# A change to a kernel

A Trainium2 kernel in raw Bass. Each change is traced through the code before it is run; then its result is given, and at the end why.

## The inputs

From the reference program:

~~~python
kernel_name = 'mk_seq_preln_d1_jaxref_r4_775e1c'
~~~

The reference program's inputs, by name, type and shape:

~~~text
L0_attn_x: float32 [16, 512, 256]
L0_attn_alpha: float32 []
L0_attn_Wq: float32 [256, 256]
L0_attn_bq: float32 [256]
L0_attn_Wk: float32 [256, 256]
L0_attn_bk: float32 [256]
L0_attn_Wv: float32 [256, 256]
L0_attn_bv: float32 [256]
L0_attn_W_o: float32 [16, 16, 16]
L0_attn_Wfc: float32 [256, 256]
L0_attn_bfc: float32 [256]
L0_ffn_W1: float32 [8, 256, 512]
L0_ffn_b1: float32 [8, 512]
L0_ffn_W3: float32 [8, 256, 512]
L0_ffn_b3: float32 [8, 512]
L0_ffn_W2: float32 [8, 512, 256]
L0_ffn_b2: float32 [8, 256]
L0_ffn_Wg: float32 [256, 8]
L0_ffn_bg: float32 [8]
L0_ffn_Wf: float32 [256, 256]
L0_ffn_bf: float32 [256]
~~~

## The kernel

This version passes the check below. Parts that the changes do not touch are left out, as marked.

~~~python
import numpy as np
import concourse.bass as bass
from concourse import mybir
from contextlib import ExitStack
F32 = mybir.dt.float32
F16 = mybir.dt.float16
BF16 = mybir.dt.bfloat16
I32 = mybir.dt.int32
U32 = mybir.dt.uint32
U16 = mybir.dt.uint16
ALU = mybir.AluOpType
ACT = mybir.ActivationFunctionType
AX = mybir.AxisListType
P = 128
B, S, D, H, HD = 16, 512, 256, 16, 16
MAX_W, MIN_W = 120, 24
HALF_MAX = MAX_W // 2
NT = S // P
NC = D // P
PAIRS = H // 2
Q = 64
NK = S // Q
ROUNDS = 2 * NK
WIN = Q + 2 * HALF_MAX
MAX_LEAD = 3
VALUE_LAG = 2
# ... lines 27 to 39 stand in the diff
BOUND = 1.01 * float(np.sqrt(D * P))
W_TINY = 2.0 ** -30
X_SCALE = 2.0 ** 10
# ... lines 43 to 48 left out
N_MATS, MAT = 3, NC * HID
assert MAT == KC * D
def window(k):
    lo, hi = max(0, Q * k - HALF_MAX), min(S, Q * k + Q + HALF_MAX)
    return lo, hi, lo - (Q * k - HALF_MAX)
def exists(b):
    return 0 <= b < B
def wait(eng, sem, value):
# ... lines 57 to 67 stand in the diff
             7: ("R", -2, 0), 9: ("QK", 3, 1), 10: ("G", -1, 0), 11: ("G", -1, 1), 12: ("QK", 3, 2), 13: ("M", 1, 0),
             14: ("G", -1, 2), 15: ("QK", 3, 3)}
def shared_bank_jobs():
# ... lines 71 to 84 left out
def filled(eng, s_full, stage, b, k):
    if exists(b):
        bank, _, value = job(stage, b, k)
        eng.wait_ge(s_full[bank], value)
def taken(eng, s_free, stage, b, k):
    if exists(b):
        bank, _, value = job(stage, b, k)
        eng.wait_ge(s_free[bank], value)
# ... lines 93 to 98 left out
def loaded_expert(i):
    return (i + 1) // 2 if i % 2 and 0 <= (i + 1) // 2 < NE else None
def split_expert(i):
# ... lines 102 to 111 stand in the diff
            return ctx.enter_context(nc.sbuf_tensor(name, shape, dt))
        def sem(name):
            return ctx.enter_context(nc.semaphore(name))
# ... lines 115 to 143 left out
        s_w2 = [sem(f"s_w2in{p}") for p in range(2)]
        s_w2f = [sem(f"s_w2fst{p}") for p in range(2)]
        s_b2c = sem("s_b2c")
        s_b2, s_b2a, s_b2p, s_id, s_wt, s_wtc, s_wf, s_wfc, s_wcc, s_bias = (
            sem(n) for n in ("s_b2", "s_b2a", "s_b2p", "s_id", "s_wt", "s_wtc", "s_wfp", "s_wfc", "s_wcc", "s_bias"))
        s_ld, s_wo, s_wz, s_mag, s_all, s_iota, s_exp, s_exped, s_wc, s_flu = (
            sem(n) for n in ("s_ld", "s_wo", "s_wz", "s_mag", "s_all", "s_iota", "s_exp", "s_exped", "s_wc", "s_flu"))
# ... lines 151 to 153 left out
        def _(sp):
# ... lines 155 to 164 left out
            for n, dst in (("bfc", keep["bfc_row"]), ("bf", keep["bf_row"])):
                sp.dma_start(dst[:], io[n].rearrange("(a n) -> a n", a=1).to_broadcast([P, D])).then_inc(s_ld, 16)
            sp.dma_start(keep["bg_row"][:], io["bg"].rearrange("(a n) -> a n", a=1).to_broadcast([P, 8])).then_inc(s_ld, 16)
            sp.dma_start(keep["wg"][:], io["Wg"].rearrange("(c p) n -> p c n", p=P)).then_inc(s_ld, 16)
            sp.dma_start(last2[:], io["x"][:, S - 2:S, :]).then_inc(s_ld, 16)
            sp.dma_start(alpha[:], io["alpha"].to_broadcast([P, 1])).then_inc(s_ld, 16)
            for k in range(2):
                sp.dma_start(first2[:, k:k + 1], io["x"][0:1, S - 2 + k, 0:1].to_broadcast([P, 1])).then_inc(s_ld, 16)
            for k, n in enumerate(("b1", "b3")):
                sp.dma_start(keep["b13"][:, k, :, :], io[n].rearrange("e (m p) -> p e m", p=P), allow_slow_non_contiguous=True).then_inc(s_ld, 16)
# ... lines 175 to 183 left out
        def _(pool):
            nc.gpsimd.iota(dist_i[:], pattern=[[1, WIN]], base=-HALF_MAX, channel_multiplier=-1).then_inc(s_iota, 1)
            for name in ("ident", "ident_bf", "ident_h"):
# ... lines 187 to 193 stand in the diff
            pool.drain()
            nc.gpsimd.affine_select(out=keep["before_bf"][:], in_=keep["ones_bf"][:], compare_op=ALU.is_gt, fill=0.0,
                                    base=0, pattern=[[1, P]], channel_multiplier=-1)
            nc.gpsimd.tensor_copy(keep["expert_row"][:], expert_i[:])
            nc.gpsimd.tensor_copy(keep["token"][:], token_i[:])
            nc.gpsimd.tensor_scalar(keep["region_row"][:], expert_i[:], float(REGION), -float(REGION), ALU.mult, ALU.add)
            for name in ("ident", "ident_bf", "ident_h"):
                last = nc.gpsimd.affine_select(out=keep[name][:], in_=keep[name][:], compare_op=ALU.not_equal, fill=1.0,
# ... lines 202 to 206 left out
            nc.gpsimd.partition_all_reduce(mag_all[:], mag[:], P, bass.bass_isa.ReduceOp.max).then_inc(s_all, 1)
            pool.wait_ge(s_flu, 1)
            nc.gpsimd.partition_all_reduce(fluct_all[:], fluct[:], P, bass.bass_isa.ReduceOp.add).then_inc(s_all, 1)
        @block.scalar
        def _(act):
            def load_w2(e):
                act.dma_start(w2[e % 2][:], io["W2"][e].rearrange("(c p) d -> p c d", p=P)).then_inc(s_w2[e % 2], 16)
            def sigmoid_exp(k):
                act.wait_ge(s_exp, k + 1)
                nc.scalar.activation(sg[:, 4 * k + 1:4 * k + 2], sg[:, 4 * k:4 * k + 1], ACT.Exp, scale=-1.0).then_inc(s_exped, 1)
            load_w2(0)
            load_w2(1)
            def copy_transposed(e):
                act.wait_ge(s_wt, e + 1)
                nc.scalar.activation(w2_t[e % 2][:], p_w2t[:, e % 2], ACT.Copy).then_inc(s_wtc, 1)
# ... lines 222 to 224 left out
            for e in range(NE):
# ... lines 226 to 230 left out
                nc.scalar.activation(w2f[e % 2][:], p_w2f[:, e % 2], ACT.Copy).then_inc(s_wfc, 1)
# ... lines 232 to 247 left out
            def transposes(e):
                pe.wait_ge(s_w2[e % 2], 16 * (e // 2 + 1))
                for c in range(NC):
                    for k in range(KC):
                        last = nc.tensor.transpose(p_w2t[:, e % 2, c, P * k:P * k + P], w2[e % 2][:, k, P * c:P * c + P], keep["ident"][:])
                last.then_inc(s_wt, 1)
# ... lines 254 to 280 left out
        def _(dve):
# ... lines 282 to 290 left out
            nc.vector.tensor_copy(b2_all[:], b2_t[:, :, :, None].to_broadcast([P, NC, NE, P])).then_inc(s_b2a, 1)
# ... lines 292 to 298 left out
            for k in range(2):
                last = nc.vector.tensor_reduce(out=mag[:, M_BQ + k:M_BQ + k + 1], in_=b_cols[:, NC * k:NC * k + NC],
                                               axis=AX.X, op=ALU.max, apply_absolute_value=True)
            for k in range(2):
                last = nc.vector.tensor_reduce(out=mag[:, M_EB + NE * k:M_EB + NE * k + NE], in_=keep["b13"][:, k], axis=AX.X, op=ALU.max,
                                               apply_absolute_value=True)
            last.then_inc(s_mag, 1)
            dve.wait_ge(s_b2p, 1)
            nc.vector.tensor_copy(keep["b2_rows"][:], p_w2f[:].rearrange("p a k d -> p (a k) d")).then_inc(s_b2c, 1)
# ... lines 308 to 379 left out
def build_attention(nc, io, keep):
    with ExitStack() as ctx:
        def sb(name, shape, dt=F32):
            return ctx.enter_context(nc.sbuf_tensor(name, shape, dt))
        def pb(name, shape, dt=F32):
            return ctx.enter_context(nc.psum_tensor(name, shape, dt))
        def sem(name):
            return ctx.enter_context(nc.semaphore(name))
        xt = [sb(f"x_in{p}", [P, NT, D]) for p in range(HELD)]
# ... lines 389 to 391 left out
        rows = [sb(f"rows{p}", [P, NT, ROW], F16) for p in range(3)]
# ... lines 393 to 413 left out
        gw = [sb(f"gw{j}", [P, NT]) for j in range(TOPK)]
# ... lines 415 to 419 left out
        ranks, first = sb("ranks", [P, 2, NT, NE]), [sb(f"first{j}", [P, NT]) for j in range(TOPK)]
        qs, ks, v, mx = keep["qs"], keep["ks"], keep["v"], keep["mx"]
        unscale = keep["unscale"]
        cnt_i, cnt_f = sb("cnt_i", [P, NE], I32), sb("cnt_f", [P, NE])
        first_f, fill_f = sb("first_f", [P, NE + 1]), sb("fill_f", [P, NE])
        mags, w_pow = sb("mags", [P, NE, N_MATS]), sb("w_pow", [P, NE, N_MATS])
        bound = sb("bound", [P, 2, NE])
        s_tab, s_mags, s_fill = sem("s_tab"), sem("s_mags"), sem("s_fill_first")
# ... lines 428 to 443 left out
        s_stack = [[sem(f"s_stack{gk}{p}") for p in range(2)] for gk in range(2)]
        s_mrow = sem("s_mrow")
        s_x2st, s_scat = sem("s_x2st"), [sem(f"s_scat{p}") for p in range(3)]
        s_lg, s_ge, s_ch, s_xo = sem("s_lg"), sem("s_ge"), sem("s_ch"), sem("s_xo")
        s_mv1, s_rs1, s_xn = sem("s_mv1"), sem("s_rs1"), sem("s_xn")
        s_mv2, s_rs2, s_x2n = sem("s_mv2"), sem("s_rs2"), sem("s_x2n")
        s_full = [sem(f"s_full{p}") for p in range(2)]
        s_free = [sem(f"s_free{p}") for p in range(2)]
        s_xh, s_qk = sem("s_xh"), sem("s_qk")
        s_sc, s_mx = sem("s_sc"), sem("s_mx")
        s_st, s_pr, s_pv = sem("s_st"), sem("s_pr"), sem("s_pv")
        s_placed = sem("s_placed")
        s_att, s_res, s_hi2, s_lo2 = sem("s_att"), sem("s_res"), sem("s_hi2"), sem("s_lo2")
        s_taken = sem("s_taken")
# ... lines 458 to 463 left out
        def _(sp):
# ... lines 465 to 467 left out
            def load_x(b):
                taken(sp, s_free, "D", b - HELD, 1)
                sp.dma_start(xt[b % HELD][:], io["x"][b].rearrange("(t p) d -> p t d", p=P)).then_inc(s_x[b % 2], 16)
# ... lines 471 to 542 left out
            sp.wait_ge(s_fill, 16)
        @block.gpsimd
        def _(pool):
# ... lines 546 to 554 left out
                taken(pool, s_free, "QK", b, k)
                nc.gpsimd.tensor_tensor(qk_lo[:, k, :], qf[:, k, :], qk_hi[:, k, :], ALU.subtract).then_inc(s_qk, 1)
# ... lines 557 to 569 stand in the diff
                    pool.drain()
                nc.gpsimd.tensor_tensor(pos[:], ranks[:, 0], runs[:, 0:NT, :], ALU.add)
                pool.drain()
                nc.gpsimd.tensor_copy(runs[:, 0, :], runs[:, NT, :])
                nc.gpsimd.tensor_tensor(pos[:], pos[:], keep["region_row"][:, None, :].to_broadcast([P, NT, NE]), ALU.add)
                nc.gpsimd.tensor_scalar(keep["token"][:], keep["token"][:], float(S), 0.0, ALU.add, ALU.add)
                pool.drain()
                for j in range(TOPK):
                    nc.gpsimd.tensor_tensor(pick2[:], one[j][:], pos[:], ALU.mult)
                    pool.drain()
                    for half in (4, 2):
                        nc.gpsimd.tensor_tensor(pick2[:, :, 0:half], pick2[:, :, 0:half], pick2[:, :, half:2 * half], ALU.add)
                        pool.drain()
                    nc.gpsimd.tensor_tensor(slot[:], pick2[:, :, 0], pick2[:, :, 1], ALU.add)
                    pool.drain()
                    last = nc.gpsimd.tensor_copy(slots[b % 3][:, j, :], slot[:])
# ... lines 586 to 591 stand in the diff
            def all_magnitudes(e):
                pool.wait_ge(s_wsum, e + 1)
# ... lines 594 to 597 left out
            def residual_bias(b):
                pool.wait_ge(s_xn, b + 1)
                nc.gpsimd.tensor_tensor(xt[b % HELD][:], xt[b % HELD][:], keep["bfc_row"][:, None, :].to_broadcast([P, NT, D]), ALU.add).then_inc(s_res, 1)
# ... lines 601 to 603 left out
            def low_rows(b):
                pool.wait_ge(s_hi2, b + 1)
                nc.gpsimd.tensor_tensor(rows[b % 3][:, :, D:2 * D], x2n[:], rows[b % 3][:, :, 0:D], ALU.subtract).then_inc(s_lo2, 1)
# ... lines 607 to 641 left out
            for p in range(3):
                pool.wait_ge(s_scat[p], 16 * TOPK * NT * len(range(p, B, 3)))
        @block.scalar
        def _(act):
# ... lines 646 to 651 left out
            def transposed_hi(b, c):
# ... lines 653 to 656 left out
                nc.scalar.activation(xh[b % 2][:, c, :], p_sh[:, bank, :], ACT.Copy).then_inc(s_xh, 1)
            def scaled_qk(b, k):
# ... lines 659 to 662 left out
                nc.scalar.activation(qf[:, k, :], p_sh[:, bank, :], ACT.Identity, bias=keep["qk_bias"][:, k:k + 1],
                                     scale=unscale[:, k // 2:k // 2 + 1])
                nc.scalar.activation(qk_hi[:, k, :], p_sh[:, bank, :], ACT.Identity, bias=keep["qk_bias"][:, k:k + 1],
                                     scale=unscale[:, k // 2:k // 2 + 1]).then_inc(s_free[bank], 1)
            def scaled_values(b, k):
# ... lines 668 to 671 left out
                nc.scalar.activation(v[b % 3][:, 4 * k:4 * k + 4, :, 0:HD].rearrange("p j u d -> p (j u) d"),
                                     p_sh[:, bank, :].rearrange("p (n d) -> p n d", d=HD), ACT.Copy, scale=unscale[:, 2:3]).then_inc(s_free[bank], 1)
            def exps(b, n):
                r = ROUNDS * b + n
                lo, hi, _ = window(n % NK)
                act.wait_ge(s_st, r + 1)
                wait(act, s_pv, r - 2)
                nc.scalar.activation(probs[r % 3][:, :, 0:hi - lo].rearrange("p (e s) w -> p e s w", e=2),
                                     p_exp[:, :, 0:2 * WIN].rearrange("p e (s w) -> p e s w", s=2)[:, :, :, 0:hi - lo],
                                     ACT.Exp, scale=unscale[:, 3:4]).then_inc(s_pr, 1)
            def maxima(b):
# ... lines 683 to 685 left out
                nc.scalar.activation(m_rows[:], p_sh[0:Q, bank, 0:P], ACT.Copy, scale=-1.0 / M_SCALE).then_inc(s_free[bank], 1)
            def gate_operand(b, c):
                bank, _, full = job("G", b, c)
                act.wait_ge(s_full[bank], full)
                nc.scalar.activation(xt2[:, c, :], p_sh[:, bank, :], ACT.Copy).then_inc(s_free[bank], 1)
            def high_rows(b):
                act.wait_ge(s_x2n, b + 1)
                wait(act, s_scat[b % 3], 128 * (b // 3))
                nc.scalar.activation(rows[b % 3][:, :, 0:D], x2n[:], ACT.Copy).then_inc(s_hi2, 1)
# ... lines 695 to 773 left out
        def _(dve):
# ... lines 775 to 789 left out
            def first_stats(b):
# ... lines 791 to 796 left out
                nc.vector.tensor_scalar(var1[:], mv1[:, :, 1], EPS, X_SCALE ** -2, ALU.add, ALU.mult).then_inc(s_mv1, 1)
# ... lines 798 to 805 left out
            def magnitudes(e):
                dve.wait_ge(s_magr, 16 * e + 16)
                nc.vector.tensor_reduce(out=w_sum[:], in_=w_rows[:].rearrange("p q k -> p k q"), axis=AX.X, op=ALU.max).then_inc(s_wsum, 1)
# ... lines 809 to 817 left out
            def row_max(r):
                b, gk, k = r // ROUNDS, r % ROUNDS // NK, r % NK
                lo, hi, _ = window(k)
                if r % ROUNDS == 0:
                    filled(dve, s_full, "M", b - 2, 0)
                dve.wait_ge(s_sc, r + 1)
                maxes = mx[:, b % 2, 0:Q].rearrange("p (e s k) -> p e s k", e=2, k=NK)[:, :, 2 * gk:2 * gk + 2, k]
                nc.vector.tensor_reduce(out=maxes, in_=p_max[:, :, 0:2 * WIN].rearrange("p e (s w) -> p e s w", s=2)[:, :, :, 0:hi - lo],
                                        axis=AX.X, op=ALU.max).then_inc(s_mx, 1)
# ... lines 827 to 841 left out
            def residual(b, k):
# ... lines 843 to 847 left out
                nc.vector.tensor_tensor(x2[:, 2 * k:2 * k + 2, :], p_sh[:, bank, :].rearrange("p (t d) -> p t d", t=2),
                                        xt[b % HELD][:, 2 * k:2 * k + 2, :], ALU.add).then_inc(s_free[bank], 1)
# ... lines 850 to 854 left out
            def residual_out(b):
                dve.drain()
                nc.vector.tensor_tensor(x2[:], x2[:], keep["bf_row"][:, None, :].to_broadcast([P, NT, D]), ALU.add).then_inc(s_xo, 1)
            def logits(b):
                bank, _, full = job("G", b, 2)
                dve.wait_ge(s_full[bank], full)
                nc.vector.scalar_tensor_tensor(lg[:], p_sh[:, bank, 0:NT * NE].rearrange("p (t e) -> p t e", t=NT), 1.0 / X_SCALE,
                                               keep["bg_row"][:, None, :].to_broadcast([P, NT, NE]), ALU.mult, ALU.add).then_inc(s_free[bank], 1)
# ... lines 863 to 873 left out
            def choose(b, j):
# ... lines 875 to 881 left out
                nc.vector.tensor_tensor(pick[:], one[j][:], keep["expert_row"][:, None, :].to_broadcast([P, NT, NE]), ALU.mult)
# ... lines 883 to 889 left out
                else:
                    nc.vector.tensor_tensor(chosen[:], one[0][:], one[1][:], ALU.add).then_inc(s_ch, 1)
            def expert_tables():
                dve.wait_ge(s_placed, B)
                table = keep["table"]
                counts = keep["runs"][:, 0, :]
                nc.vector.tensor_scalar(cnt_i[:], counts, float(FT - 1), None, ALU.add)
                nc.vector.memset(first_f[:], 0.0)
                nc.vector.scalar_tensor_tensor(fill_f[:], keep["expert_row"][:], float(REGION), counts, ALU.mult, ALU.add)
                dve.drain()
# ... lines 900 to 911 stand in the diff
                nc.vector.tensor_scalar(mags[:], mags[:], W_TINY, None, ALU.max)
                dve.drain()
                nc.vector.tensor_scalar(w_pow[:].bitcast(U32), mags[:].bitcast(U32), 0x7F800000, None, ALU.bitwise_and)
                for k in range(2):
                    nc.vector.scalar_tensor_tensor(bound[:, k, :], mags[:, :, k], BOUND, keep["b_mag"][:, k, :], ALU.mult, ALU.add)
                dve.drain()
                nc.vector.tensor_tensor(bound[:, 0, :], bound[:, 0, :], bound[:, 1, :], ALU.mult)
                for k in range(2):
                    nc.vector.tensor_scalar(keep["undo13"][:, k, :], w_pow[:, :, k], 1.0 / (W_TOP * X_SCALE), None, ALU.mult)
                dve.drain()
                nc.vector.tensor_scalar(bound[:, 0, :].bitcast(U32), bound[:, 0, :].bitcast(U32), 0x7F800000, None, ALU.bitwise_and)
                dve.drain()
                nc.vector.reciprocal(keep["h_scale"][:], bound[:, 0, :])
# ... lines 925 to 930 stand in the diff
                for c in range(NC):
                    transposed_lo(b, c)
# ... lines 933 to 986 left out
        def _(pe):
# ... lines 988 to 991 left out
            def transposes(stage, b, c, src, ready):
                bank = shared(stage, b, c)
                if c == 0:
                    pe.wait_ge(ready, b + 1)
                for t in range(NT):
                    last = nc.tensor.transpose(p_sh[:, bank, P * t:P * t + P], src[:, t, P * c:P * c + P], keep["ident"][:])
                last.then_inc(s_full[bank], 1)
# ... lines 999 to 1022 left out
            def masked_scores(scores, n, left, right, depth):
                gk, k = n // NK, n % NK
                lo, hi, off = window(k)
# ... lines 1026 to 1039 left out
            def score_for_max(r):
# ... lines 1041 to 1044 left out
                masked_scores(p_max, n, qs[b % 2], ks[b % 2], 3 * HD).then_inc(s_sc, 1)
# ... lines 1046 to 1050 left out
            def weigh_values(r):
                b, gk, k = r // ROUNDS, r % ROUNDS // NK, r % NK
                lo, hi, _ = window(k)
# ... lines 1054 to 1128 left out
                    if exists(i - 2) and n == 7:
                        rank(i - 2)
def build_kept(nc, ctx):
# ... lines 1132 to 1138 stand in the diff
        return ctx.enter_context(nc.sbuf_tensor(name, shape, dt))
    for n in ("q", "k", "v"):
        keep[f"w{n}_hi"] = sb(f"w{n}_hi", [P, NC, D], F16)
        keep[f"w{n}_lo"] = sb(f"w{n}_lo", [P, NC, D], F16)
# ... lines 1143 to 1157 left out
    keep["ks"] = [sb(f"ks{p}", [P, PAIRS, S], F16) for p in range(2)]
    keep["v"] = [sb(f"v{p}", [P, NK, H // 2, 2 * HD]) for p in range(3)]
    keep["mx"] = sb("mx", [P, 2, P])
def build_experts(nc, io, kept):
    with ExitStack() as ctx:
        def sb(name, shape, dt=F32):
            return ctx.enter_context(nc.sbuf_tensor(name, shape, dt))
        def pb(name, shape, dt=F32):
            return ctx.enter_context(nc.psum_tensor(name, shape, dt))
# ... lines 1167 to 1374 stand in the diff
    io["w2f"] = nc.dram_tensor("w2f_scratch", [NE, P, MAT], F32, kind="Internal").ap()
    io["w_split"] = nc.dram_tensor("w_split", [NE, 2, P, N_MATS * MAT], F16, kind="Internal").ap()
    io["w_mags"] = nc.dram_tensor("w_mags", [NE, P, N_MATS], F32, kind="Internal").ap()
    with ExitStack() as ctx:
        kept = build_kept(nc, ctx)
        build_routing_kept(nc, ctx, kept)
        with ExitStack() as inner:
            build_attention_kept(nc, inner, kept)
            build_setup(nc, io, kept)
# ... lines 1384 to 1395 left out
    arrays, io = {}, {}
# ... lines 1397 to 1409 left out
        io[name] = nc.dram_tensor(f"in_{name}", a.shape, _mybir.dt.from_np(a.dtype), kind="ExternalInput").ap()
# ... lines 1411 to 1414 left out
~~~

## The check

Each version is built for the chip and then run in the instruction-level simulator with its race detector on. The run must end, and the outputs must be finite and agree with the reference within bounds. A version can fail by a data race, a semaphore race, a deadlock, NaN or inf, wrong values, a read of memory that it has not written, or a refusal by the build. The simulator fills memory that was never written with NaN and refuses most reads of bytes that still belong to an earlier tile. The race detector takes semaphore waits and drains, with what follows from them, as order. Queue order serves between TensorE's matmuls and transposes, except in the row-tile case below; on another engine it does not order a compute instruction's write after an earlier compute instruction's read, whatever the distance. It also counts as data races, when nothing orders them, two engines on one PSUM bank and 32-partition quadrant, reads included; two matmuls from different row tiles of one tiling mode into one bank and quadrant; and two Pool instructions in which different Q7 cores both read or both write the same 16 partitions, the cores being counted from each operand's start partition. A wait on an engine's compute instruction covers its earlier compute instructions. Most reads of SBUF or PSUM bytes last written under another tensor's name are refused, padding included.

## Change 1, to the kernel above

~~~diff
--- before.py
+++ after.py
@@ -27,13 +27,16 @@
 HELD = 6
 EPS = 1e-5
 NE, HID, TOPK = 8, 512, 2
-FT = 512
+FT = 256
 NB = FT // P
+MIN_TILES = 2
+FILL = MIN_TILES * FT
 KC = HID // P
 TOKENS = B * S
-REGION = TOKENS + FT
-META = 8
-M_TOKEN, M_GATES, M_FIRST = 0, 2, 6
+REGION = TOKENS + FILL
+META = 6
+M_TOKEN, M_GATE, M_SECOND = 0, 2, 4
+USED = 4
 ROW = 2 * D + META
 NOWHERE = 1 << 20
 NEG = -1e30
@@ -57,11 +60,10 @@
     if value <= 0:
         return
     eng.wait_ge(sem, value)
-def wait_on_tick(nc, pool, tick, column, sem, value):
+def after(eng, sem, value):
     if isinstance(value, int) and value <= 0:
         return
-    pool.wait_ge(sem, value)
-    nc.gpsimd.tensor_tensor(tick[:, column:column + 1], tick[:, NB:NB + 1], tick[:, NB:NB + 1], ALU.add)
+    eng.wait_ge(sem, value)
 LEAD_BATCHES = 2
 FIRST_STEP, LAST_STEP = -1, B + 2
 JOB_SLOTS = {0: ("V", 1, 0), 1: ("V", 1, 1), 2: ("T", 3, 0), 3: ("T", 3, 1), 4: ("D", -1, 0), 5: ("D", -1, 1), 6: ("QK", 3, 0),
@@ -102,10 +104,10 @@
     return i // 2 if i % 2 == 0 and 0 <= i // 2 < NE else None
 def stored_expert(i):
     return (i - 1) // 2 if i % 2 and 0 <= (i - 1) // 2 < NE else None
-T_COUNT, T_FIRST, T_FILL = range(3)
+T_COUNT, T_FIRST, T_FILL, T_LAST = range(4)
 def fill(nc, sp, io, kept, e, s_fill):
     at = sp.value_load(kept["table"][0:1, T_FILL, e:e + 1], min_val=e * REGION, max_val=e * REGION + TOKENS)
-    sp.dma_start(io["routed"][bass.ds(at, FT), :].rearrange("(p b) r -> p b r", p=P), kept["fill_rows"][:]).then_inc(s_fill, 16)
+    sp.dma_start(io["routed"][bass.ds(at, FILL), :].rearrange("(p b) r -> p b r", p=P), kept["fill_rows"][:]).then_inc(s_fill, 16)
 def build_setup(nc, io, keep):
     with ExitStack() as ctx:
         def sb(name, shape, dt=F32):
@@ -187,7 +189,6 @@
                 nc.gpsimd.memset(keep[name][:], 0.0)
             nc.gpsimd.memset(keep["neg_half"][:], -0.5)
             nc.gpsimd.memset(keep["half"][:], 0.5)
-            nc.gpsimd.memset(keep["tick"][:], 0.0)
             nc.gpsimd.memset(keep["ones_bf"][:], 1.0)
             nc.gpsimd.iota(expert_i[:], pattern=[[1, NE]], base=1, channel_multiplier=0)
             nc.gpsimd.iota(token_i[:], pattern=[[P, NT]], base=0, channel_multiplier=1)
@@ -557,13 +558,11 @@
             def place(b):
                 runs = keep["runs"]
                 words = rows[b % 3][:, :, 2 * D:ROW]
-                gate_words = words[:, :, M_GATES:M_GATES + 4].bitcast(F32)
                 taken(pool, s_free, "R", b, 0)
                 nc.gpsimd.tensor_tensor(runs[:, 1, :], runs[:, 0, :], ranks[:, 1, 0, :], ALU.add)
                 nc.gpsimd.tensor_copy(words[:, :, M_TOKEN:M_TOKEN + 2].bitcast(I32)[:, :, 0], keep["token"][:])
-                nc.gpsimd.tensor_copy(gate_words[:, :, 0], gw[0][:])
-                nc.gpsimd.tensor_copy(gate_words[:, :, 1], gw[1][:])
-                nc.gpsimd.tensor_copy(words[:, :, M_FIRST:M_FIRST + 2].bitcast(F32)[:, :, 0], first[0][:])
+                nc.gpsimd.tensor_copy(words[:, :, M_GATE:M_GATE + 2].bitcast(F32)[:, :, 0], gw[0][:])
+                nc.gpsimd.tensor_copy(words[:, :, M_SECOND:M_SECOND + 2].bitcast(F32)[:, :, 0], gw[1][:])
                 pool.drain()
                 for t in range(1, NT):
                     nc.gpsimd.tensor_tensor(runs[:, t + 1, :], runs[:, t, :], ranks[:, 1, t, :], ALU.add)
@@ -586,6 +585,12 @@
                 last.then_inc(s_placed, 1)
                 pool.drain()
             def scatter(b, j):
+                if j:
+                    words = rows[b % 3][:, :, 2 * D:ROW]
+                    pool.wait_ge(s_scat[b % 3], 128 * (b // 3) + 64)
+                    nc.gpsimd.tensor_copy(words[:, :, M_GATE:M_GATE + 2].bitcast(F32)[:, :, 0],
+                                          words[:, :, M_SECOND:M_SECOND + 2].bitcast(F32)[:, :, 0])
+                    pool.drain()
                 for t in range(NT):
                     nc.gpsimd.indirect_dma_start(out=io["routed"], out_offset=bass.IndirectOffsetOnAxis(
                         ap=slots[b % 3][:, j, t:t + 1], axis=0), in_=rows[b % 3][:, t, :].bitcast(U16), in_offset=None).then_inc(s_scat[b % 3], 16)
@@ -900,12 +905,13 @@
                 nc.vector.tensor_scalar(cnt_i[:], cnt_i[:], FT.bit_length() - 1, None, ALU.logical_shift_right)
                 nc.vector.tensor_scalar(table[:, T_FILL, :], fill_f[:], -float(REGION), None, ALU.add)
                 dve.drain()
-                nc.vector.tensor_scalar(cnt_f[:], cnt_i[:], 1.0, None, ALU.max)
+                nc.vector.tensor_scalar(cnt_f[:], cnt_i[:], float(MIN_TILES), None, ALU.max)
                 dve.drain()
                 nc.vector.tensor_copy(table[:, T_COUNT, :], cnt_f[:])
                 for e in range(NE):
                     nc.vector.tensor_tensor(first_f[:, e + 1:e + 2], first_f[:, e:e + 1], cnt_f[:, e:e + 1], ALU.add)
                     dve.drain()
+                nc.vector.tensor_scalar(table[:, T_LAST, :], first_f[:, 1:NE + 1], -1.0, None, ALU.add)
                 nc.vector.tensor_copy(table[:, T_FIRST, :], first_f[:, 0:NE]).then_inc(s_tab, 1)
             def expert_scales():
                 dve.wait_ge(s_mags, 48)
@@ -925,6 +931,13 @@
                 nc.vector.scalar_tensor_tensor(keep["undo2"][:], w_pow[:, :, 2], 1.0 / (W_TOP * W_TOP), bound[:, 0, :], ALU.mult, ALU.mult)
                 dve.drain()
                 nc.vector.tensor_scalar(keep["h_scale"][:], keep["h_scale"][:], W_TOP, None, ALU.mult)
+                def over_parts(x):
+                    return x[:, :, None].to_broadcast([P, NE, KC])
+                nc.vector.tensor_tensor(keep["undo"][:], keep["undo13"][:, 0, :], keep["undo13"][:, 1, :], ALU.mult)
+                nc.vector.tensor_tensor(keep["b13"][:, 0], keep["b13"][:, 0], over_parts(keep["undo13"][:, 1, :]), ALU.mult)
+                nc.vector.reciprocal(keep["redo3"][:], keep["undo13"][:, 1, :])
+                dve.drain()
+                nc.vector.tensor_tensor(keep["b13"][:, 1], keep["b13"][:, 1], over_parts(keep["redo3"]), ALU.mult)
             for b in range(LEAD_BATCHES):
                 norm_part_stats(b, range(NT))
                 first_stats(b)
@@ -1132,7 +1145,7 @@
     def sb(name, shape, dt=F32):
         return ctx.enter_context(nc.sbuf_tensor(name, shape, dt))
     keep = {"ident": sb("ident", [P, P]), "ident_h": sb("ident_h", [P, P], F16), "bf_row": sb("bf_row", [P, D]),
-            "runs": sb("runs", [P, NT + 1, NE]), "expert_row": sb("expert_row", [P, NE]), "tick": sb("tick", [P, NB + 1])}
+            "runs": sb("runs", [P, NT + 1, NE]), "expert_row": sb("expert_row", [P, NE])}
     return keep
 def build_attention_kept(nc, ctx, keep):
     def sb(name, shape, dt=F32):
@@ -1167,208 +1180,229 @@
         def sem(name):
             return ctx.enter_context(nc.semaphore(name))
         w = [kept["w_first"]] + [[sb(f"w_{n}{e}", [P, N_MATS, MAT], F16) for n in ("hi", "lo")] for e in range(1, NE)]
-        tile_rows = sb("tile_rows", [P, NB, ROW], U16)
-        meta_next = sb("meta_next", [P, NB, META], U16)
-        meta = sb("meta", [P, NB, META], U16)
-        gate = sb("gate", [P, NB])
-        gate_2 = sb("gate_2", [P, NB])
-        xt = [sb(f"xt_{n}", [P, NC, FT], F16) for n in ("hi", "lo")]
-        t1 = [sb(f"t1_{p}", [P, FT]) for p in range(2)]
-        t3 = [sb(f"t3_{p}", [P, FT]) for p in range(2)]
-        hf = [sb(f"hf_{p}", [P, FT]) for p in range(2)]
+        tile_rows = sb("tile_rows", [P, NB, 2 * D], U16)
+        words = sb("words", [P, NB, USED], U16)
+        tokens, nought = sb("tokens", [P, NB], I32), sb("nought", [P, 1], I32)
+        xt = sb("xt_parts", [P, 2, NC, FT], F16)
+        t1 = [sb(f"t1_{m}", [P, FT]) for m in range(KC)]
+        t3 = [sb(f"t3_{q}", [P, 2, FT]) for q in range(2)]
+        hf = [sb(f"hf_{q}", [P, 2, FT]) for q in range(2)]
         h = [sb(f"h_{n}", [P, KC, FT], F16) for n in ("hi", "lo")]
         y = sb("y", [P, NB, D])
         yw = sb("yw", [P, NB, D])
-        p_h = pb("p_h", [P, 2, 2, FT])
-        p_y = pb("p_y", [P, 2, 2, D])
-        p_t = pb("p_t", [P, 2, NC, FT], F16)
+        p_h = pb("p_h", [P, KC, 2, FT])
+        p_y = pb("p_y", [P, NB, D])
+        p_t = pb("p_t", [P, 2, 2 * NC, FT], F16)
         s_w = [sem(f"s_w{e}") for e in range(NE)]
-        s_fill, s_rows, s_t, s_tc, s_meta = sem("s_fill"), sem("s_rows"), sem("s_t"), sem("s_tc"), sem("s_meta")
-        s_h, s_t1, s_t3, s_p, s_silu, s_hi, s_lo = (sem(n) for n in ("s_h13", "s_t1", "s_t3", "s_prod", "s_silu", "s_hhi", "s_hlo"))
-        s_y, s_yb, s_yw, s_sc = sem("s_y"), sem("s_yb"), sem("s_yw"), sem("s_ysc")
-        s_next = sem("s_next")
+        s_fill, s_rows, s_words, s_tc = sem("s_fill"), sem("s_rows"), sem("s_words"), sem("s_tc")
+        s_t = sem("s_t")
+        s_h, s_t1, s_p, s_hi, s_lo = (sem(n) for n in ("s_h13", "s_t1", "s_prod", "s_hhi", "s_hlo"))
+        s_r, s_y, s_yw, s_tok = sem("s_result"), sem("s_y"), sem("s_yw"), sem("s_tokens")
+        s_sc = [sem(f"s_ysc{b}") for b in range(NB)]
         block = ctx.enter_context(nc.Block())
         MAX_TILES = TOKENS // FT
+        XT_PARTS = 2
+        def load_count(eng, e):
+            return eng.value_load(kept["table"][0:1, T_COUNT, e:e + 1], min_val=MIN_TILES, max_val=MAX_TILES)
+        def load_first(eng, e):
+            return eng.value_load(kept["table"][0:1, T_FIRST, e:e + 1], min_val=MIN_TILES * e, max_val=MAX_TILES * e)
+        def load_last(eng, e):
+            return eng.value_load(kept["table"][0:1, T_LAST, e:e + 1], min_val=MIN_TILES * (e + 1) - 1, max_val=MAX_TILES * (e + 1) - 1)
         def tiles(eng, body):
             for e in range(NE):
-                count = eng.value_load(kept["table"][0:1, T_COUNT, e:e + 1], min_val=1, max_val=MAX_TILES)
-                first = eng.value_load(kept["table"][0:1, T_FIRST, e:e + 1], min_val=e, max_val=e * MAX_TILES)
-                with eng.Fori(0, count) as j:
-                    body(e, j, first + j)
+                body(e, load_last(eng, e - 1) if e else None, e - 1)
+                count, first = load_count(eng, e), load_first(eng, e)
+                with eng.Fori(0, count - 1) as j:
+                    body(e, first + j, e)
+            return load_last(eng, NE - 1)
         @block.sync
         def _(sp):
             def weights(e):
                 for part in range(2):
                     sp.dma_start(w[e][part][:], io["w_split"][e, part].rearrange("p (k c) -> p k c", k=N_MATS)).then_inc(s_w[e], 16)
-            def load(e, j, g):
-                sp.wait_ge(s_t, g)
-                sp.wait_ge(s_next, g)
-                sp.dma_start(tile_rows[:], io["routed"][bass.ds(e * REGION + j * FT, FT), :].rearrange("(b p) r -> p b r", p=P)).then_inc(s_rows, 16)
+            def load(at, g):
+                after(sp, s_t, g)
+                sp.dma_start(tile_rows[:], io["routed"][bass.ds(at, FT), 0:2 * D].rearrange("(b p) r -> p b r", p=P)).then_inc(s_rows, 16)
             for e in range(NE):
                 if e:
                     sp.wait_ge(s_fill, 16 * e)
-                count = sp.value_load(kept["table"][0:1, T_COUNT, e:e + 1], min_val=1, max_val=MAX_TILES)
-                first = sp.value_load(kept["table"][0:1, T_FIRST, e:e + 1], min_val=e, max_val=e * MAX_TILES)
-                load(e, 0, first)
+                load(e * REGION, load_first(sp, e) if e else 0)
                 if e + 1 < NE:
                     fill(nc, sp, io, kept, e + 1, s_fill)
                     weights(e + 1)
-                with sp.Fori(1, count) as j:
-                    load(e, j, first + j)
-            last = sp.value_load(kept["table"][0:1, T_FIRST, NE - 1:NE], min_val=NE - 1, max_val=NE * MAX_TILES)
-            count = sp.value_load(kept["table"][0:1, T_COUNT, NE - 1:NE], min_val=1, max_val=MAX_TILES)
-            load(0, 0, last + count)
+                count, first = load_count(sp, e), load_first(sp, e)
+                with sp.Fori(0, count - 1) as j:
+                    load(e * REGION + FT + j * FT, first + j + 1)
+            last_tile = load_last(sp, NE - 1)
+            load(0, last_tile + 1)
         @block.tensor
         def _(pe):
             def transposes(g):
                 pe.wait_ge(s_rows, 16 * g + 16)
-                pe.wait_ge(s_tc, 4 * g)
+                after(pe, s_tc, XT_PARTS * g)
                 for part in range(2):
                     for c in range(NC):
                         for b in range(NB):
                             last = nc.tensor.transpose(p_t[:, part, c, P * b:P * b + P], tile_rows[:, b, D * part + P * c:D * part + P * c + P].bitcast(F16),
                                                        kept["ident_h"][:])
                 last.then_inc(s_t, 1)
-            transposes(0)
-            def hidden(e, g, m):
+            def hidden(e, p, m):
                 if m == 0:
-                    pe.wait_ge(s_tc, 4 * g + 4)
-                pe.wait_ge(s_t3, 4 * g + max(m - 1, 0))
-                pe.wait_ge(s_t1, 4 * g + max(m - 1, 0))
+                    pe.wait_ge(s_tc, XT_PARTS if p is None else XT_PARTS * p + 2 * XT_PARTS)
+                if m % 2 == 0 and p is not None:
+                    pe.wait_ge(s_p, KC * p + m + 2)
                 for k in range(2):
                     for n, (a, x) in enumerate(((0, 0), (0, 1), (1, 0))):
                         for c in range(NC):
-                            last = nc.tensor.matmul(p_h[:, m % 2, k, :], w[e][a][:, k, HID * c + P * m:HID * c + P * m + P], xt[x][:, c, :],
+                            last = nc.tensor.matmul(p_h[:, m, k, :], w[e][a][:, k, HID * c + P * m:HID * c + P * m + P], xt[:, x, c, :],
                                                     start=(n == 0 and c == 0), stop=(n == 2 and c == NC - 1))
                 last.then_inc(s_h, 1)
             def result(e, g, m):
                 if m == 0:
-                    pe.wait_ge(s_yb, 2 * g)
-                pe.wait_ge(s_lo, 4 * g + (m + 1))
+                    after(pe, s_y, g)
+                if m % 2 == 0:
+                    pe.wait_ge(s_lo, 2 * g + m // 2 + 1)
                 for b in range(NB):
                     for n, (a, v) in enumerate(((0, 0), (0, 1), (1, 0))):
-                        last = nc.tensor.matmul(p_y[:, b // 2, b % 2, :], h[a][:, m, P * b:P * b + P], w[e][v][:, 2, D * m:D * m + D],
-                                                start=(m == 0 and n == 0 and b % 2 == 0), stop=(m == KC - 1 and n == 2),
+                        last = nc.tensor.matmul(p_y[:, b, :], h[a][:, m, P * b:P * b + P], w[e][v][:, 2, D * m:D * m + D],
+                                                start=(m == 0 and n == 0 and b == 0), stop=(m == KC - 1 and n == 2),
                                                 skip_group_check=True)
-                if m == KC - 1:
-                    last.then_inc(s_y, 1)
-            def body(e, j, g):
-                for m in range(KC):
-                    hidden(e, g, m)
-                for m in range(KC):
-                    if m == KC // 2:
-                        transposes(g + 1)
-                    result(e, g, m)
-            for e in range(NE):
-                if e:
+                if m % 2:
+                    last.then_inc(s_r, 1)
+            def body(e, p, before):
+                if e and before != e:
                     pe.wait_ge(s_w[e], 32)
-                count = pe.value_load(kept["table"][0:1, T_COUNT, e:e + 1], min_val=1, max_val=MAX_TILES)
-                first = pe.value_load(kept["table"][0:1, T_FIRST, e:e + 1], min_val=e, max_val=e * MAX_TILES)
-                with pe.Fori(0, count) as j:
-                    body(e, j, first + j)
+                hidden(e, p, 0)
+                hidden(e, p, 1)
+                if p is not None:
+                    result(before, p, 0)
+                transposes(1 if p is None else p + 2)
+                hidden(e, p, 2)
+                hidden(e, p, 3)
+                if p is not None:
+                    for m in range(1, KC):
+                        result(before, p, m)
+            transposes(0)
+            last_tile = tiles(pe, body)
+            for m in range(KC):
+                result(NE - 1, last_tile, m)
         @block.scalar
         def _(act):
-            def copy_parts(g):
+            def high_columns(g):
                 act.wait_ge(s_t, g + 1)
-                act.wait_ge(s_h, 4 * g)
-                for c in range(NC):
-                    nc.scalar.activation(xt[0][:, c, :], p_t[:, 0, c, :], ACT.Copy).then_inc(s_tc, 1)
-            copy_parts(0)
-            def body(e, j, g):
-                for m in range(KC + 1):
-                    if m < KC:
-                        act.wait_ge(s_h, 4 * g + (m + 1))
-                        act.wait_ge(s_p, 4 * g + max(m - 1, 0))
-                        nc.scalar.activation(t1[m % 2][:], p_h[:, m % 2, 0, :], ACT.Identity, bias=kept["b13"][:, 0, e, m:m + 1],
-                                             scale=kept["undo13"][:, 0, e:e + 1]).then_inc(s_t1, 1)
-                    if m >= 1:
-                        k = m - 1
-                        act.wait_ge(s_p, 4 * g + (k + 1))
-                        nc.scalar.activation(hf[k % 2][:], t3[k % 2][:], ACT.Silu).then_inc(s_silu, 1)
-                        act.drain()
-                        if k == 0:
-                            act.wait_ge(s_y, g)
-                        nc.scalar.activation(h[0][:, k, :], hf[k % 2][:], ACT.Copy, scale=kept["h_scale"][:, e:e + 1]).then_inc(s_hi, 1)
-                copy_parts(g + 1)
-                act.wait_ge(s_sc, 64 * g)
+                after(act, s_h, KC * g)
+                nc.scalar.activation(xt[:, 0], p_t[:, 0, 0:NC], ACT.Copy).then_inc(s_tc, 1)
+            high_columns(0)
+            def first_factor(e, g, m):
+                act.wait_ge(s_h, KC * g + m + 1)
+                nc.scalar.activation(t1[m][:], p_h[:, m, 0, :], ACT.Identity, bias=kept["b13"][:, 0, e, m:m + 1],
+                                     scale=kept["undo"][:, e:e + 1]).then_inc(s_t1, 1)
+            def silu(e, g, p, q):
+                act.wait_ge(s_p, KC * g + 2 * q + 2)
+                nc.scalar.activation(hf[q][:], t3[q][:], ACT.Silu)
+                act.drain()
+                if p is not None:
+                    act.wait_ge(s_r, 2 * p + q + 1)
+                nc.scalar.activation(h[0][:, 2 * q:2 * q + 2, :], hf[q][:], ACT.Copy, scale=kept["h_scale"][:, e:e + 1]).then_inc(s_hi, 1)
+            def load_words(at, g):
+                after(act, s_tok, NB * g)
+                act.dma_start(words[:], io["routed"][bass.ds(at, FT), 2 * D:2 * D + USED].rearrange("(b p) r -> p b r", p=P)).then_inc(s_words, 16)
+            def weighted(g):
+                act.wait_ge(s_words, 16 * g + 16)
+                act.wait_ge(s_y, g + 1)
                 for b in range(NB):
-                    if b % 2 == 0:
-                        act.wait_ge(s_yb, 2 * g + b // 2 + 1)
-                    nc.scalar.activation(yw[:, b, :], y[:, b, :], ACT.Copy, scale=gate[:, b:b + 1]).then_inc(s_yw, 1)
-            tiles(act, body)
+                    after(act, s_sc[b], 16 * g)
+                    nc.scalar.activation(yw[:, b, :], y[:, b, :], ACT.Copy,
+                                         scale=words[:, b, M_GATE:M_GATE + 2].bitcast(F32)).then_inc(s_yw, 1)
+            def body(e, p, at):
+                g = 0 if p is None else p + 1
+                first_factor(e, g, 0)
+                first_factor(e, g, 1)
+                if p is not None:
+                    load_words(at, p)
+                first_factor(e, g, 2)
+                high_columns(g + 1)
+                first_factor(e, g, 3)
+                silu(e, g, p, 0)
+                silu(e, g, p, 1)
+                if p is not None:
+                    weighted(p)
+            at = None
+            for e in range(NE):
+                body(e, load_last(act, e - 1) if e else None, at)
+                count, first = load_count(act, e), load_first(act, e)
+                with act.Fori(0, count - 1) as j:
+                    body(e, first + j, e * REGION + j * FT)
+                at = e * REGION + count * FT - FT
+            last_tile = load_last(act, NE - 1)
+            load_words(at, last_tile)
+            weighted(last_tile)
         @block.vector
         def _(dve):
-            def copy_parts(g):
+            def copy_columns(g):
                 dve.wait_ge(s_t, g + 1)
-                dve.wait_ge(s_h, 4 * g)
-                for c in range(NC):
-                    nc.vector.tensor_copy(xt[1][:, c, :], p_t[:, 1, c, :]).then_inc(s_tc, 1)
-            def next_words():
-                dve.drain()
-                nc.vector.tensor_copy(meta_next[:], tile_rows[:, :, 2 * D:ROW]).then_inc(s_next, 1)
-            def gate_weights(e, g):
-                dve.drain()
-                dve.wait_ge(s_yw, 4 * g)
-                dve.wait_ge(s_sc, 64 * g)
-                nc.vector.tensor_copy(meta[:], meta_next[:]).then_inc(s_meta, 1)
-                weights, first = meta_next[:, :, M_GATES:M_GATES + 4].bitcast(F32), meta_next[:, :, M_FIRST:M_FIRST + 2].bitcast(F32)[:, :, 0]
-                nc.vector.scalar_tensor_tensor(gate[:], first, float(e + 1), weights[:, :, 0], ALU.is_equal, ALU.mult)
-                nc.vector.scalar_tensor_tensor(gate_2[:], first, float(e + 1), weights[:, :, 1], ALU.not_equal, ALU.mult)
-                dve.drain()
-                nc.vector.tensor_tensor(gate[:], gate[:], gate_2[:], ALU.add)
-            copy_parts(0)
-            next_words()
-            def split(e, g, k):
-                dve.wait_ge(s_hi, 4 * g + (k + 1))
-                nc.vector.scalar_tensor_tensor(h[1][:, k, :], hf[k % 2][:], kept["h_scale"][:, e:e + 1], h[0][:, k, :],
+                after(dve, s_h, KC * g)
+                nc.vector.tensor_copy(xt[:, 1], p_t[:, 1, 0:NC]).then_inc(s_tc, 1)
+            def product(e, g, m):
+                dve.wait_ge(s_t1, KC * g + m + 1)
+                nc.vector.scalar_tensor_tensor(t3[m // 2][:, m % 2, :], p_h[:, m, 1, :], kept["b13"][:, 1, e, m:m + 1], t1[m][:],
+                                               ALU.add, ALU.mult).then_inc(s_p, 1)
+            def split(e, g, q):
+                dve.wait_ge(s_hi, 2 * g + q + 1)
+                nc.vector.scalar_tensor_tensor(h[1][:, 2 * q:2 * q + 2, :], hf[q][:], kept["h_scale"][:, e:e + 1], h[0][:, 2 * q:2 * q + 2, :],
                                                ALU.mult, ALU.subtract).then_inc(s_lo, 1)
-            def body(e, j, g):
-                for m in range(KC):
-                    dve.wait_ge(s_h, 4 * g + (m + 1))
-                    dve.wait_ge(s_silu, 4 * g + max(m - 1, 0))
-                    nc.vector.tensor_scalar(t3[m % 2][:], p_h[:, m % 2, 1, :], kept["undo13"][:, 1, e:e + 1], kept["b13"][:, 1, e, m:m + 1],
-                                            ALU.mult, ALU.add).then_inc(s_t3, 1)
-                    dve.drain()
-                    dve.wait_ge(s_t1, 4 * g + (m + 1))
-                    nc.vector.tensor_tensor(t3[m % 2][:], t3[m % 2][:], t1[m % 2][:], ALU.mult).then_inc(s_p, 1)
-                    if m >= 1:
-                        split(e, g, m - 1)
-                split(e, g, KC - 1)
-                copy_parts(g + 1)
-                gate_weights(e, g)
-                next_words()
-                dve.wait_ge(s_y, g + 1)
-                dve.wait_ge(s_yw, 4 * g)
-                for k in range(2):
-                    nc.vector.scalar_tensor_tensor(y[:, 2 * k:2 * k + 2, :], p_y[:, k], kept["undo2"][:, e:e + 1],
-                                                   kept["b2_rows"][:, e, None, :].to_broadcast([P, 2, D]), ALU.mult, ALU.add).then_inc(s_yb, 1)
-            tiles(dve, body)
+            def take_result(e, g):
+                dve.wait_ge(s_r, 2 * g + 2)
+                after(dve, s_yw, NB * g)
+                nc.vector.scalar_tensor_tensor(y[:], p_y[:], kept["undo2"][:, e:e + 1],
+                                               kept["b2_rows"][:, e, None, :].to_broadcast([P, NB, D]), ALU.mult, ALU.add).then_inc(s_y, 1)
+            def body(e, p, before):
+                g = 0 if p is None else p + 1
+                for m in range(KC - 1):
+                    product(e, g, m)
+                copy_columns(g + 1)
+                product(e, g, KC - 1)
+                split(e, g, 0)
+                if p is not None:
+                    take_result(before, p)
+                split(e, g, 1)
+            copy_columns(0)
+            take_result(NE - 1, tiles(dve, body))
         @block.gpsimd
         def _(pool):
-            def body(e, j, g):
-                pool.drain()
-                pool.wait_ge(s_meta, g + 1)
+            def body(g):
                 for b in range(NB):
-                    wait_on_tick(nc, pool, kept["tick"], b, s_yw, 4 * g + (b + 1))
+                    if b == 0:
+                        after(pool, s_sc[NB - 1], 16 * g)
+                    pool.wait_ge(s_yw, NB * g + (b + 1))
+                    nc.gpsimd.tensor_tensor(tokens[:, b:b + 1], words[:, b, M_TOKEN:M_TOKEN + 2].bitcast(I32),
+                                            nought[:], ALU.add).then_inc(s_tok, 1)
+                    pool.drain()
                     nc.gpsimd.indirect_dma_start(out=io["out"].rearrange("b s d -> (b s) d"), out_offset=bass.IndirectOffsetOnAxis(
-                        ap=meta[:, b, M_TOKEN:M_TOKEN + 2].bitcast(I32), axis=0), in_=yw[:, b, :], in_offset=None,
-                        bounds_check=TOKENS - 1, oob_is_err=False, compute_op=ALU.add).then_inc(s_sc, 16)
-            tiles(pool, body)
-            last = pool.value_load(kept["table"][0:1, T_FIRST, NE - 1:NE], min_val=NE - 1, max_val=NE * MAX_TILES)
-            count = pool.value_load(kept["table"][0:1, T_COUNT, NE - 1:NE], min_val=1, max_val=MAX_TILES)
-            pool.wait_ge(s_sc, 64 * (last + count))
+                        ap=tokens[:, b:b + 1], axis=0), in_=yw[:, b, :], in_offset=None,
+                        bounds_check=TOKENS - 1, oob_is_err=False, compute_op=ALU.add).then_inc(s_sc[b], 16)
+            nc.gpsimd.memset(nought[:], 0)
+            pool.drain()
+            last_tile = load_last(pool, NE - 1)
+            body(0)
+            with pool.Fori(1, last_tile + 1) as g:
+                body(g)
+            for b in range(NB):
+                pool.wait_ge(s_sc[b], 16 * last_tile + 16)
 def build_routing_kept(nc, ctx, keep):
     def sb(name, shape, dt=F32):
         return ctx.enter_context(nc.sbuf_tensor(name, shape, dt))
     keep["b_mag"] = sb("b_mag", [P, 2, NE])
     keep["w_first"] = [sb(f"w_first_{n}", [P, N_MATS, MAT], F16) for n in ("hi", "lo")]
-    keep["fill_rows"] = sb("fill_rows", [P, NB, ROW], U16)
+    keep["fill_rows"] = sb("fill_rows", [P, FILL // P, ROW], U16)
+    keep["undo"] = sb("undo", [P, NE])
+    keep["redo3"] = sb("redo3", [P, NE])
     keep["b13"] = sb("b13", [P, 2, NE, KC])
     keep["b2_rows"] = sb("b2_rows", [P, NE, D])
     keep["h_scale"] = sb("h_scale", [P, NE])
     keep["undo13"] = sb("undo13", [P, 2, NE])
     keep["undo2"] = sb("undo2", [P, NE])
-    keep["table"] = sb("table", [P, 3, NE], I32)
+    keep["table"] = sb("table", [P, 4, NE], I32)
 def build_program(nc, io):
     io = dict(io)
     io["routed"] = nc.dram_tensor("routed", [NE * REGION, ROW], U16, kind="Internal").ap()
~~~

### Trace

1. The hunks, in order.
   - Constants: FT 512 to 256 (NB=2), FILL=512, META 8 to 6, ROW=518, new M_GATE, M_SECOND and USED.
   - `wait_on_tick` becomes `after`.
   - `T_LAST` joins the table, and `fill` writes FILL rows.
   - The `tick` memset goes.
   - `place` writes two gate words.
   - `scatter` rewrites the gate word when j=1.
   - `expert_tables` takes at least 2 tiles and writes `T_LAST`.
   - `expert_scales` makes `undo` and `redo3` and rescales `b13`.
   - `tick` leaves the kept tensors.
   - `build_experts` is pipelined one tile behind, with new buffers, banks and semaphores.
   - `fill_rows`, `undo`, `redo3` and `table` are allocated.

2. Constants and fill. REGION is 8192+512 = 8704, as before. `fill_rows` is [P, 4, 518], and the destination of 512 rows split by `(p b)` gives b=4, so the shapes agree. Tiles of an expert read max(ceil(n/256), 2)*256 rows. That is at most max(n+255, 512), and scatter plus fill cover n+512 rows. ROW*2 = 1036 bytes is a multiple of 4, so the 32-bit views at 1024, 1028 and 1032 stay aligned. The first contents of `fill_rows` are set in lines left out.

3. Scatter. Does the j=1 copy overwrite words that j=0 DMAs still read? `pool.wait_ge(s_scat[b % 3], 128 * (b // 3) + 64)`: a batch makes 8 DMAs of 16, so 128. At b=4 the count is 128+64, which is every increment issued so far, so partial counts of several DMAs cannot meet it. The copy reads M_SECOND, which `place` wrote before its drains, and a drain precedes the j=1 DMAs. Closed.

4. Tables. 256.bit_length()-1 = 8 is the right shift. `first_f` is drained after the last sum, so `T_LAST` = first[e+1]-1 reads settled data. `s_tab` sits on the following instruction, and its wait covers the earlier one. Counts are at least 2, so every `Fori(0, count - 1)` has at least one trip.

5. Scales. With u0, u1 from `undo13`: t1 = h0*u0*u1 + b1*u1 and t3 = (h1 + b3/u1)*t1 = (h1*u1+b3)*(h0*u0+b1), the old product. `undo13` is drained earlier. `redo3` is drained before `b13[:, 1]` is scaled. `undo` and `redo3` are allocated before attention and written before any read.

6. PSUM. `p_h` is 4 banks, one per m holding both k; `p_y` is 512 fp32, one bank; `p_t` is 2*4*256*2 = 4096 bytes, one bank per part. The total is 7 of 8. In `p_h`, the k=1 `start` clears the bits of the k=0 half. The Trainium skill (PSUM page) says only bits are cleared and the data stays; the k=0 group is already complete, so its sums survive. In `p_y` only m=0, b=0, n=0 starts, and b=1 then finds clear bits and overwrites.

7. Do ScalarE and VectorE now meet in bank m? `first_factor` reads half 0 and raises `s_t1`; `product` reads half 1 only after `s_t1` reaches 4g+m+1. The next `hidden` waits for `s_p` at 4p+2 (m=0, serving m=1 also) and 4p+4 (m=2). For p=0 that is 2 and 4, exactly the products of tile 0. The bank is never shared.

8. Tile numbering. Expert 0 first runs p=None, g=0; the loop gives p=0.. up to first+count-2. Expert 1 opens with p=`T_LAST`[0], so g=first[1]. `transposes(p + 2)` prefetches g+1. At the end it needs one extra load, which `load(0, last_tile + 1)` supplies.

9. SBUF reuse.
   - `xt`: both copies wait for `s_h` at 4 per finished tile.
   - `t3`: `product` waits for `s_t1`, which ScalarE raises after the previous tile's Silu.
   - `t1`: ScalarE has already waited for all 4 products of the previous tile.
   - `hf`: the `s_p` wait for tile g covers VectorE's earlier `split`, which in turn waited for `s_hi` from ScalarE's own read.
   - `h[0]`: waits for `s_r` at 2p+q+1, the results m=2q and 2q+1. `h[1]` inherits that through `s_hi`.
   - `p_y`: `result` waits for `s_y` at p.
   - `p_t`: waits for both `s_tc` increments; ScalarE reads one bank and VectorE the other.

10. Words and output. `load_words` for tile p waits for `s_tok` at 2p, so both token copies of p-1 are done. These waited for `s_yw`, so ScalarE's gate reads are done too. It lacks a wait on `s_fill`; does it race the fill? ScalarE has just waited for `s_h` of tile p+1, behind `s_rows` of tile p and SyncE's `s_fill` wait. Closed through the chain. Addresses: `e * REGION + j * FT` goes with p=first+j, and the crossing uses count*FT-FT.

11. `tokens[:, 0]` is rewritten in tile g after `s_yw` at 2g+1. ScalarE raised that after `s_sc[0]` at 16g, so the old DMA has landed. The b=0 DMA also waits for `s_sc[1]` at 16g, so accumulates of different tiles, which may name one token, never overlap. Within one tile, an expert's real rows name distinct tokens. The 32-bit integer add on GpSimd is exact, per the Trainium skill's GPSIMD page. `nought` is set and drained first.

12. Is there a cycle of waits? In body g, ScalarE's Silu parts need `s_r` of p, raised by TensorE late in body g. Those results need `s_lo` of p, from VectorE's body p, and `s_y` at p, from its `take_result(p-1)`. VectorE's `take_result(p)` needs only `s_r` 2p+2. ScalarE's `weighted(p)` follows its own Silu work. `high_columns(g+1)` needs hidden 3, which waits for products of p. Every edge goes back in time. Final: `result` on `last_tile`, `take_result`, `load_words` and `weighted` each run once, and GpSimd waits for 16*last+16.

13. No fault is found. The riskiest new access is the single `words` buffer refilled by ScalarE's DMA; `after(act, s_tok, NB * g)` closes it. What remains is register use by the extra `value_load` calls and the unseen setting of `fill_rows`. The forecast is a pass.

Verdict before the run: it passes the check (chance of passing: 82 in 100).

### Result

The version passed the check. It also gave the right result on a Trainium2 chip.

## Why change 1 passed

A near version read memory that it had not written, or went out of bounds:

~~~text
RuntimeError: Attempt to read data for sbuf tensor rows0 (id: 92) accessed memory that's potentially conflicting with
  - w2f1 (line 114, 
~~~

From that version to this one:

~~~diff
--- before.py
+++ after.py
@@ -35,5 +35,5 @@
 TOKENS = B * S
 REGION = TOKENS + FILL
-META = 8
+META = 6
 M_TOKEN, M_GATE, M_SECOND = 0, 2, 4
 USED = 4
@@ -1193,5 +1193,5 @@
         p_h = pb("p_h", [P, KC, 2, FT])
         p_y = pb("p_y", [P, NB, D])
-        p_t = pb("p_t", [P, 2, NC, FT], F16)
+        p_t = pb("p_t", [P, 2, 2 * NC, FT], F16)
         s_w = [sem(f"s_w{e}") for e in range(NE)]
         s_fill, s_rows, s_words, s_tc = sem("s_fill"), sem("s_rows"), sem("s_words"), sem("s_tc")
@@ -1292,5 +1292,5 @@
                 act.wait_ge(s_t, g + 1)
                 after(act, s_h, KC * g)
-                nc.scalar.activation(xt[:, 0], p_t[:, 0], ACT.Copy).then_inc(s_tc, 1)
+                nc.scalar.activation(xt[:, 0], p_t[:, 0, 0:NC], ACT.Copy).then_inc(s_tc, 1)
             high_columns(0)
             def first_factor(e, g, m):
@@ -1343,5 +1343,5 @@
                 dve.wait_ge(s_t, g + 1)
                 after(dve, s_h, KC * g)
-                nc.vector.tensor_copy(xt[:, 1], p_t[:, 1]).then_inc(s_tc, 1)
+                nc.vector.tensor_copy(xt[:, 1], p_t[:, 1, 0:NC]).then_inc(s_tc, 1)
             def product(e, g, m):
                 dve.wait_ge(s_t1, KC * g + m + 1)
~~~

The easiest place to break is the width of a routing row. `scatter` sends `rows[b % 3][:, t, :]` whole, so each of its `ROW` words must have a writer. `high_rows` writes words 0 to 255 and `low_rows` 256 to 511. `place` writes the token at 512 and 513, the gate at 514 and 515, and the second gate at 516 and 517. `META = 6` gives ROW = 518, so nothing is left over.

The near version had `META = 8`, hence 520 words, with the same three metadata writes. Words 518 and 519 of every row had no writer. The message names `rows0` as the tensor read and `w2f1`, a setup buffer, as the conflicting one; the reading instruction is likely the `indirect_dma_start` in `scatter`. The rule is the check's own: most reads of bytes last written under another tensor's name are refused. The other lines that differ concern PSUM only: they widen `p_t`, whose two parts took 2048 bytes together, so that ScalarE and VectorE each read a bank of their own. They do not touch `rows`.

The kernel before the change also had `META = 8`, but there `M_FIRST` at 6 was filled from `first[0]`. The change drops that copy, and the narrower row goes with it. The later loads take only `0:2 * D` and `2 * D:2 * D + USED`; the leftover words would therefore probably not have altered the output (not run).

The trace in hindsight. The forecast was right, on reasons that are sound but incomplete. One printed clause is false: step 12 says that `take_result(p)` needs only `s_r` 2p+2, but `after(dve, s_yw, NB * g)` makes it wait for `s_yw` at 2p as well. ScalarE raises that in `weighted(p-1)`, one body earlier, so no cycle follows and the verdict stands. On the near version's fault, step 2 came nearest: it lists the 32-bit views at 1024, 1028 and 1032 in a row of 1036 bytes, which do cover the row, but it uses them only for alignment and never asks who writes the last words. Step 13 named the `words` buffer as the riskiest access instead. The recounts hold: 128 per batch on `s_scat`, 192 at b=4, and 7 PSUM banks. The result settles the doubts left open in steps 2 and 13, the unseen setting of `fill_rows` and the registers for the extra `value_load` calls.

To carry over. When a change drops a field from a row that a DMA sends whole, recount the words written against the row's width; a leftover word still holds an earlier tensor's bytes or, in memory that was never written, the simulator's NaN fill.
